# A change to a kernel

A Trainium2 kernel in raw Bass. Each change is traced through the code before it is run; then its result is given, and at the end why.

## The inputs

From the reference program:

~~~python
kernel_name = 'mk_decoder_preln_d1_seqx_r8_1812f3'
~~~

The reference program's inputs, by name, type and shape:

~~~text
x: float32 [8, 128, 512]
ctx_4096: float32 [8, 128, 512]
pos_BxS2: int32 [8, 128]
mask_BxSxS2_ik0: int32 [8, 128, 128]
L0_attn_Wq: float32 [512, 512]
L0_attn_Wk: float32 [512, 128]
L0_attn_Wv: float32 [512, 128]
L0_attn_Wo: float32 [512, 512]
L0_xattn_Wq: float32 [512, 4096]
L0_xattn_Wk: float32 [512, 1024]
L0_xattn_Wv: float32 [512, 1024]
L0_xattn_Wo: float32 [4096, 512]
L0_ffn_router_weight: float32 [64, 512]
L0_ffn_router_bias: float32 [64]
L0_ffn_expert_bias: float32 [64, 512]
~~~

## The kernel

This version passes the check below. Parts that the changes do not touch are left out, as marked.

~~~python
from contextlib import ExitStack
import math
import concourse.bass as bass
from concourse import mybir
F32 = mybir.dt.float32
F32R = mybir.dt.float32r
I32 = mybir.dt.int32
U32 = mybir.dt.uint32
ALU = mybir.AluOpType
ACT = mybir.ActivationFunctionType
AX = mybir.AxisListType
P = 128
NB = 8
E = 512
EC = E // P
NU = 8
UH = 4
NG = 8
# ... lines 19 to 27 left out
NE = 64
# ... lines 29 to 32 left out
def decoder(nc, x, ctx, pos, mask, wq_s, wk_s, wv_s, wo_s, wq_x, wk_x, wv_x, wo_x,
# ... lines 34 to 36 left out
    with ExitStack() as whole:
        def sem(name):
            return whole.enter_context(nc.semaphore(name))
        def keep(name, shape, dt=F32):
            return whole.enter_context(nc.sbuf_tensor(name, shape, dt))
# ... lines 42 to 60 left out
        first = ExitStack()
        def one(name, shape, dt=F32):
            return first.enter_context(nc.sbuf_tensor(name, shape, dt))
# ... lines 64 to 96 left out
        first.close()
        second = ExitStack()
        def two(name, shape, dt=F32):
            return second.enter_context(nc.sbuf_tensor(name, shape, dt))
# ... lines 101 to 118 left out
        def three(name, shape, dt=F32):
            return third.enter_context(nc.sbuf_tensor(name, shape, dt))
        xn3 = three("xn3", [P, NB, E])
        xn3T = three("xn3T", [P, EC, NB * P])
        rw = three("rw", [NE, E])
        rwT = three("rwT", [P, EC, NE])
        rb_row = three("rb_row", [P, NE])
        eb = three("eb", [P, E])
        lg = three("lg", [P, NB, NE])
# ... lines 128 to 130 left out
        lsh = three("lsh", [P, NB, NE])
        lex = three("lex", [P, NB, NE])
        lsc = three("lsc", [P, NB, NE])
        top = three("top", [P, NB, TOP])
        cut = three("cut", [P, NB, NE])
        wd = three("wd", [P, NB, NE])
        wsum = three("wsum", [P, NB])
        wdT = three("wdT", [P, NB * P])
# ... lines 139 to 150 left out
        vz_zero, rest_zero = sem("vz_zero"), sem("rest_zero")
# ... lines 152 to 162 left out
        s_ready, masked, exp_done, rsum_ready = sem("s_ready"), sem("masked"), sem("exp_done"), sem("rsum_ready")
        v_hs, v_ls, pT_ls = sem("v_hs"), sem("v_ls"), sem("pT_ls")
        prob_ready, pT_ps, pT_ready, av_done = sem("prob_ready"), sem("pT_ps"), sem("pT_ready"), sem("av_done")
        xn2_ready, xn2T_ps, xn2T_hs, xn2T_ls = sem("xn2_ready"), sem("xn2T_ps"), sem("xn2T_hs"), sem("xn2T_ls")
        tab_ps, tab_ready, bias_ready = sem("tab_ps"), sem("tab_ready"), sem("bias_ready")
        qp_done, rope_ab, q_ready = sem("qp_done"), sem("rope_ab"), sem("q_ready")
# ... lines 169 to 174 left out
        ONE, STORE_ONE = 1, 16
# ... lines 176 to 198 left out
        SELF_W, KEY_W, VALUE_W = 3, 7, 11
        POOL_W = (3, 5, 7)
        places = [ring[:, 0:2, :], ring[:, 2:4, :], vx[:].rearrange("p (i n) -> p i n", i=2), kxT[:], kxr[:],
                  wo1[:, 0:2, :], wo1[:, 2:4, :]]
        def wait_for_split(engine, n):
            by_pool = len([k for k in POOL_W if k < n])
# ... lines 205 to 212 left out
        def _(sp):
# ... lines 214 to 282 left out
            sp.wait_ge(qp_done, ONE + NG * 8)
            sp.wait_ge(rope_ab, ONE + NG * 8)
            sp.dma_start(rw[:], router_w).then_inc(ffn_in, 16)
            sp.dma_start(eb[0:NE, :], expert_b).then_inc(ffn_in, 16)
            sp.dma_start(rb_row[:], router_b.rearrange("(o n) -> o n", o=1).to_broadcast([P, NE]))\
# ... lines 288 to 293 left out
        def _(pool):
            for started in (qr_ready, kxr_ready, kTz_hs, prob_ready, q_ready, ring_l):
                pool.sem_inc(started, ONE)
            pool.dma_start(posi[:], pos).then_inc(pos_in, 16)
            pool.dma_start(rope_s[:], c_rope_self).then_inc(small_in, 16)
            pool.dma_start(rows[:], c_rows).then_inc(small_in, 16)
            pool.dma_start(causal[:], c_causal).then_inc(small_in, 16)
            nc.gpsimd.memset(vz[:], 0.0).then_inc(vz_zero, 1)
            pool.wait_ge(pos_ready, 1)
            for b in range(NB):
                pool.indirect_dma_start(out=rope_x[:, b, :], out_offset=None, in_=c_rope_cross,
                                        in_offset=bass.IndirectOffsetOnAxis(ap=posu[:, b:b + 1], axis=0))\
                    .then_inc(gathered, 16)
            def normalise(i, n, read):
                pool.wait_ge(pT_ps, ONE + read)
                for half, h in HALVES:
                    pool.wait_ge(rsum_ready, ONE + 2 * n + half + 1)
                    nc.gpsimd.tensor_tensor(probs[:, i, h], exps[:, i, h],
                                            rsums[:, i, h].unsqueeze(2).to_broadcast([P, UH // 2, P]), ALU.mult)\
                        .then_inc(prob_ready, 1)
            def query_sum(r):
                pool.wait_ge(qab_done, ONE + r + 1)
                pool.wait_ge(qT_ps, ONE + r)
                by_group = "p (g j d) -> p g j d"
                nc.gpsimd.tensor_tensor(qr[:].rearrange("p (j g d) -> p g j d", j=GH, g=NG),
                                        qa[:].rearrange(by_group, g=NG, j=GH), qb[:].rearrange(by_group, g=NG, j=GH),
                                        ALU.add).then_inc(qr_ready, 1)
            def spread_keys_high(r):
                pool.wait_ge(kT_hs, ONE + r + 1)
                pool.wait_ge(s_ready, ONE + r * NU)
                nc.gpsimd.tensor_tensor(kTz_h[:], as_read(kT_h[:]).unsqueeze(1).to_broadcast([P, NG, P]),
                                        rows[:].unsqueeze(2).to_broadcast([P, NG, P]), ALU.mult).then_inc(kTz_hs, 1)
            def cross_key_sum(r, i):
                pool.wait_ge(kxab_done, ONE + 2 * r + i + 1)
                pool.wait_ge(kxT_ps, ONE + 2 * r)
                nc.gpsimd.tensor_tensor(kxr[:, i], kxa[:], kxb[:], ALU.add).then_inc(kxr_ready, 1)
            def self_slot(r, u, last):
                n = r * NU + u
                if u == 6 and not last:
                    spread_keys_high(r + 1)
                if not last or u + 1 < NU:
                    normalise((u + 1) % 2, n + 1, n)
                if u < 2:
                    cross_key_sum(r, u)
                if u == 2 and not last:
                    query_sum(r + 1)
            def split_pool(ks):
                for k in ks:
                    pool.wait_ge(weight_h, k + 1)
                    high, part = weights1[k][0:2]
                    nc.gpsimd.tensor_tensor(part, loaded(k), as_read(high), ALU.subtract).then_inc(pool_weight_l, 1)
            pool.wait_ge(small_in, 48)
            query_sum(0)
# ... lines 347 to 354 stand in the diff
                self_slot(r + 1, 0, False)
            def split_low(g, i, u):
                piece = ring[:, u % RING, :]
                pool.wait_ge(ring_h, ONE + g * 8 + u + 1)
                if u < GH:
                    to, high = wq_l[:, u].rearrange("p c n -> p (c n)"), wq_h[:, u].rearrange("p c n -> p (c n)")
                else:
                    to, high = wo_l[:, i, u - GH, :], wo_h[:, i, u - GH, :]
                nc.gpsimd.tensor_tensor(to, piece, as_read(high), ALU.subtract).then_inc(ring_l, 1)
            for u in range(1, NU):
                self_slot(NB - 1, u, True)
                if u in (3, 4, 5, 6):
                    split_low(0, 0, u - 3)
            pool.wait_ge(x1_ready, ONE + NB)
            def rotary_sum(m, half, head, i):
                pool.wait_ge(rope_ab, ONE + m + 1)
                nc.gpsimd.tensor_tensor(Q[:, head, half * HALF_TOK:(half + 1) * HALF_TOK], ra[:, i], rb[:, i],
                                        ALU.add).then_inc(q_ready, 1)
            for m in range(LEAD):
                rotary_sum(m, *PIECES[m], m % 2)
                if m in (4, 5):
                    normalise(m - 4, CROSS0 + m - 4, CROSS0 + m - 5)
                if m >= 3:
                    split_low(0, 0, GH + m - 3)
            def group(g, i, last):
                for b in range(NB):
                    n = CROSS0 + g * NU + b
                    if not last:
                        split_low(g + 1, 1 - i, b)
                    if b + 2 < NB or not last:
                        normalise(b % 2, n + 2, n + 1)
                    ahead, k = piece_at(b)
                    if not (ahead and last):
# ... lines 388 to 393 stand in the diff
            group(NG - 2, 0, False)
            group(NG - 1, 1, True)
        @block.scalar
        def _(act):
            for started in (v_hs, xnT_hs, cxT_hs, v_taken, v_ready, vx_ready, qT_hs, kT_hs, kxT_ready, exp_done, pT_ready,
                            at_ready, oT_hs, ring_h):
                act.sem_inc(started, ONE)
            def spread_of(first_row, end_row, measured):
                act.wait_ge(mv_done, measured)
                nc.scalar.activation(spread[:, first_row:end_row], mean_var[:, first_row:end_row, 1], ACT.Sqrt,
                                     bias=eps[:, 0:1]).then_inc(spread_done, 1)
            loads = [0]
            def load_table(function):
                n = loads[0]
                loads[0] += 1
                nc.scalar.activation(unused[:, n:n + 1], eps[:], function)
            def exponentials(i, n, used):
                act.wait_ge(prob_ready, ONE + 2 * used)
                for half, heads in HALVES:
                    act.wait_ge(masked, ONE + 2 * n + half + 1)
                    for h in range(heads.start, heads.stop):
                        last = nc.scalar.activation(exps[:, i, h, :], neg_scores[:, i, h, :], ACT.Exp,
                                                    bias=neg_max[:, i, h:h + 1], scale=-1.0,
                                                    accum_out=sums[:, i, h:h + 1])
                    last.then_inc(exp_done, 1)
            def take_probsT(i, n, used, ps):
                act.wait_ge(pT_ps, ONE + n + 1)
                act.wait_ge(av_done, ONE + used)
                nc.scalar.copy(probsT[:, i], ps[:].rearrange("p (h q) -> p h q", h=UH)).then_inc(pT_ready, 1)
            def split_high1(ks):
                for k in ks:
                    act.wait_ge(weight_in[k], 16 * len(weights1[k][2]))
                    nc.scalar.copy(weights1[k][0], loaded(k)).then_inc(weight_h, 1)
            def take_xnT(r):
                act.wait_ge(xnT_ps, ONE + r + 1)
                act.wait_ge(kv_ps, ONE + r)
                nc.scalar.copy(xnT_h[:], bank[7][:].rearrange("p (c t) -> p c t", c=EC)).then_inc(xnT_hs, 1)
            def take_v(r):
                act.wait_ge(kv_ps, ONE + r + 1)
                act.wait_ge(kab_done, ONE + r + 1)
                act.wait_ge(v_ready, ONE + r)
                nc.scalar.copy(vs[:], bank[6][:, P:2 * P]).then_inc(v_taken, 1)
            def place_v(r):
                act.wait_ge(v_taken, ONE + r + 1)
                act.wait_ge(av_done, ONE + r * NU)
                nc.scalar.copy(vz[:].rearrange("p (g c) -> p g c", c=VZ)[:, :, 0:SD],
                               vs[:].rearrange("p (g d) -> p g d", d=SD)).then_inc(v_ready, 1)
            def take_kT(r):
                act.wait_ge(kT_ps, ONE + r + 1)
                act.wait_ge(kTz_hs, ONE + r)
                nc.scalar.copy(kT_h[:], bank[6][:, 0:P]).then_inc(kT_hs, 1)
# ... lines 445 to 452 left out
            def take_kxT(r, i):
                act.wait_ge(kxT_ps, ONE + 2 * r + i + 1)
                wait_for_split(act, VALUE_W)
# ... lines 456 to 461 left out
            def take_attention(r):
                act.wait_ge(av_done, ONE + r * NU + NU)
                act.wait_ge(o_ps, ONE + r)
                nc.scalar.copy(atT[:], bank[4][:].rearrange("p (j t) -> p j t", j=GH)).then_inc(at_ready, 1)
            def self_slot(r, u, last):
                n = r * NU + u
                take_probsT(u % 2, n, r * NU + max(u - 1, 0), bank[2 + u % 2])
                if u == 6 and not last:
                    take_qT(r + 1)
                if u == 7:
                    take_attention(r)
                if not last or u + 1 < NU:
                    exponentials((u + 1) % 2, n + 1, n)
                if u == 1 and not last:
                    take_xnT(r + 1)
                if u == 3:
                    if not last:
                        take_v(r + 1)
                    take_kxT(r, 0)
                if u == 4:
                    if not last:
                        take_kT(r + 1)
                    take_vx(r, 0)
                if u == 5:
                    take_kxT(r, 1)
                if u == 6:
                    take_vx(r, 1)
                if u == 7 and not last:
                    place_v(r + 1)
                    take_cxT(r + 1)
            act.wait_ge(eps_set, 1)
            load_table(ACT.Sqrt)
            spread_of(0, 1, 1)
            take_cxT(0)
            split_high1(range(0, 2))
            take_xnT(0)
            split_high1(range(2, 5))
            take_v(0)
            take_kT(0)
            spread_of(1, NB, NB)
            load_table(ACT.Exp)
            take_qT(0)
            act.wait_ge(vz_zero, 1)
            place_v(0)
            split_high1(range(5, 7))
            exponentials(0, 0, 0)
            split_high1(range(7, 9))
            self_slot(0, 0, False)
            split_high1(range(9, 11))
            with act.Fori(0, NB - 1) as r:
# ... lines 512 to 520 stand in the diff
                    if not first_group:
                        act.wait_ge(qp_done, ONE + g * 8 - 8 + 5 + u)
                else:
                    to = wo_h[:, i, u - GH, :]
                    if not first_group:
                        act.wait_ge(y_done, ONE + g * NU - NU)
                nc.scalar.copy(to, piece).then_inc(ring_h, 1)
            def values_high(g, i):
                act.wait_ge(kv_in, 32 * (g + 1))
                nc.scalar.copy(v_h[:, i], v_in[:]).then_inc(v_hs, 1)
            def take_xn2T(b):
                act.wait_ge(xn2T_ps, b + 1)
                nc.scalar.copy(xn2T_h[:, :, b * P:(b + 1) * P],
                               bank[TURN_BANK[b]][:].rearrange("p (c t) -> p c t", c=EC)).then_inc(xn2T_hs, 1)
            for u in range(1, NU):
                self_slot(NB - 1, u, True)
                if u == 1:
                    load_table(ACT.Sqrt)
                    spread_of(0, NB - 1, 2 * NB - 1)
                    load_table(ACT.Exp)
                    act.wait_ge(kv_ps, ONE + NB)
                    act.wait_ge(kx_ps, ONE + 2 * NB)
                if u in TURN_ROW:
                    take_xn2T(TURN_ROW[u])
                if u in TABLE_ROWS:
                    a, z = TABLE_ROWS[u]
                    act.wait_ge(tab_ps, z // 2)
# ... lines 548 to 554 stand in the diff
            load_table(ACT.Exp)
# ... lines 556 to 566 stand in the diff
                for b in range(*BATCHES[k]):
                    act.wait_ge(xn3T_ps, b + 1)
                    nc.scalar.copy(xn3T[:, :, b * P:(b + 1) * P],
                                   bank[b % 2][:].rearrange("p (c t) -> p c t", c=EC)).then_inc(xn3T_ready, 1)
            def router_exponentials(k):
                a, z = BATCHES[k]
                act.wait_ge(lsh_ready, k + 1)
                nc.scalar.activation(lex[:, a:z, :], lsh[:, a:z, :], ACT.Exp).then_inc(lex_done, 1)
            def copy_weights(k):
                a, z = BATCHES[k]
                act.wait_ge(wdT_ps, k + 1)
                nc.scalar.copy(wdT[0:NE, a * P:z * P], bank[4][0:NE, 0:(z - a) * P]).then_inc(wdT_ready, 1)
            def group(g, i, last):
                for b in range(NB):
                    n = CROSS0 + g * NU + b
                    act.wait_ge(pT_ps, ONE + n + 1)
                    act.wait_ge(av_done, ONE + n)
                    nc.scalar.copy(pT_h[:], bank[4][:].rearrange("p (h q) -> p h q", h=UH)).then_inc(pT_ready, 1)
                    act.wait_ge(av_done, ONE + n + 1)
                    act.wait_ge(y_done, ONE + g * NU + b)
                    nc.scalar.copy(oT_h[:], bank[6][:].rearrange("p (h q) -> p h q", h=GH)).then_inc(oT_hs, 1)
                    if last and b == 4:
                        copy_rows(0)
                    if b + 2 < NB or not last:
                        exponentials(b % 2, n + 2, n + 1)
                    if not last:
                        split_high(g + 1, 1 - i, b)
                        if b == 3:
                            act.wait_ge(av_done, ONE + CROSS0 + g * NU)
                            values_high(g + 1, 1 - i)
                        continue
                    if b == 2:
                        act.wait_ge(rwT_ps, 1)
                        nc.scalar.copy(rwT[:], bank[5][:, 0:EC * NE].rearrange("p (c n) -> p c n", c=EC))\
                            .then_inc(rwT_ready, 1)
                    if b in (3, 6):
                        spread_of(*BATCHES[b // 3 - 1], 2 * NB + b)
                        load_table(ACT.Exp)
                    if b == 5:
                        router_exponentials(0)
                    if b == 7:
                        copy_rows(1)
                        router_exponentials(1)
                        copy_weights(0)
            with act.Fori(0, NG // 2 - 1) as g2:
                for i in range(2):
                    group(g2 * 2 + i, i, False)
            group(NG - 2, 0, False)
            group(NG - 1, 1, True)
            load_table(ACT.Sqrt)
# ... lines 617 to 623 left out
        def _(dve):
            for started in (v_ls, pT_ls, xn_ready, xnT_ls, cxT_ls, qab_done, kab_done, kr_ready, kxab_done, kT_ls, kTz_ls, qT_ls,
                            masked, rsum_ready, x1_ready, rope_ab, oT_ls, acc_done):
# ... lines 627 to 668 left out
            def split_low1(ks):
                for k in ks:
                    if k in POOL_W:
                        continue
                    dve.wait_ge(weight_h, k + 1)
                    high, part = weights1[k][0:2]
                    low(part, loaded(k), high).then_inc(weight_l, 1)
# ... lines 676 to 681 left out
            def low_cxT(r):
                dve.wait_ge(cxT_hs, ONE + r + 1)
                low(cxT_l[:], bank[5][:].rearrange("p (c t) -> p c t", c=EC), cxT_h[:]).then_inc(cxT_ls, 1)
            def rotate_q(r):
                dve.wait_ge(q_ps, ONE + r + 1)
                dve.wait_ge(qr_ready, ONE + r)
                rotate(qa[:], qb[:], bank[7][:], E // SD, SD, rope_s[:, 0:SD], rope_s[:, SD:SD + 8],
                       rope_s[:, SD + 8:2 * SD]).then_inc(qab_done, 1)
            def rotate_k(r):
                dve.wait_ge(kv_ps, ONE + r + 1)
                dve.wait_ge(kr_ready, ONE + r)
                rotate(ka[:], kb[:], bank[6][:, 0:P], NG, SD, rope_s[:, 0:SD], rope_s[:, SD:SD + 8],
                       rope_s[:, SD + 8:2 * SD]).then_inc(kab_done, 1)
                dve.wait_ge(kab_done, ONE + r + 1)
                dve.wait_ge(kT_ps, ONE + r)
                nc.vector.tensor_tensor(kr[:], ka[:], kb[:], ALU.add).then_inc(kr_ready, 1)
            def rotate_kx(r, i):
                dve.wait_ge(kx_ps, ONE + 2 * r + i + 1)
                dve.wait_ge(kxr_ready, ONE + 2 * r + i)
                tab = row(rope_x, r)
                rotate(kxa[:], kxb[:], bank[5 + i][:], 4, XD, tab[:, 0:128], tab[:, 192:256], tab[:, 128:192])\
                    .then_inc(kxab_done, 1)
            def low_kT(r):
                dve.wait_ge(kT_hs, ONE + r + 1)
                dve.wait_ge(kTz_ls, ONE + r)
                low(kT_l[:], bank[6][:, 0:P], kT_h[:]).then_inc(kT_ls, 1)
            def spread_keys_low(r):
                dve.wait_ge(kT_ls, ONE + r + 1)
                dve.wait_ge(s_ready, ONE + r * NU)
                nc.vector.tensor_tensor(kTz_l[:], kT_l[:].unsqueeze(1).to_broadcast([P, NG, P]),
                                        rows[:].unsqueeze(2).to_broadcast([P, NG, P]), ALU.mult).then_inc(kTz_ls, 1)
            def low_qT(r):
                dve.wait_ge(qT_hs, ONE + r + 1)
                low(qT_l[:], bank[7][:].rearrange("p (j t) -> p j t", j=GH), qT_h[:]).then_inc(qT_ls, 1)
            def add_attention(r):
                dve.wait_ge(o_ps, ONE + r + 1)
                nc.vector.tensor_tensor(row(X, r), bank[7][:], row(X, r), ALU.add).then_inc(x1_ready, 1)
                dve.wait_ge(x1_ready, ONE + r + 1)
                dve.sem_inc(dve_passed)
                statistics(r, r + NB)
            def self_slot(r, u, last, first=False):
                n = r * NU + u
                if not last or u + 1 < NU:
                    mask_scores((u + 1) % 2, n + 1, n, bank[(u + 1) % 2], causal[:], SELF_SCALE)
                if u == 0 and not first:
                    add_attention(r - 1)
                if u == 1 and not last:
                    norm_row(r + 1)
                if u == 6 and not last:
                    spread_keys_low(r + 1)
# ... lines 732 to 737 stand in the diff
                    if u == 1:
                        low_xnT(r + 1)
                    if u == 2:
                        rotate_q(r + 1)
                    if u == 3:
                        rotate_k(r + 1)
                    if u == 4:
                        low_kT(r + 1)
                    if u == 7:
                        low_cxT(r + 1)
            dve.wait_ge(pos_in, 16)
            nc.vector.tensor_scalar(posf[:], posi[:], 0.0, float(MAXPOS), ALU.is_lt, ALU.mult).then_inc(pos_a, 1)
            dve.wait_ge(pos_a, 1)
            nc.vector.tensor_tensor(posn[:], posi[:], posf[:], ALU.add).then_inc(pos_b, 1)
            dve.wait_ge(pos_b, 1)
            nc.vector.tensor_scalar(posu[:], posn[:], 0.0, float(MAXPOS - 1), ALU.max, ALU.min).then_inc(pos_ready, 1)
            def first_statistics(rows):
                for b in rows:
                    dve.wait_ge(x_in[b], 16)
                    nc.vector.bn_stats(stats[:, b, :], X[:, b, :]).then_inc(stats_done, 1)
                dve.wait_ge(stats_done, rows[-1] + 1)
                for b in rows:
                    nc.vector.bn_aggr(mean_var[:, b, :], stats[:, b, :]).then_inc(mv_done, 1)
                dve.wait_ge(mv_done, rows[-1] + 1)
            first_statistics(range(0, 1))
            invert_spread(0, 0, 1)
            norm_row(0)
            low_cxT(0)
            split_low1(range(0, 2))
            low_xnT(0)
            split_low1(range(2, 3))
            first_statistics(range(1, NB // 2))
            dve.wait_ge(small_in, 48)
            rotate_q(0)
            rotate_k(0)
            first_statistics(range(NB // 2, NB))
            low_kT(0)
            spread_keys_low(0)
            low_qT(0)
            invert_spread(1, 1, NB)
            split_low1(range(3, 5))
            mask_scores(0, 0, 0, bank[0], causal[:], SELF_SCALE)
            split_low1(range(5, 7))
# ... lines 781 to 787 stand in the diff
                self_slot(r + 1, 0, False)
            def norm2(b):
                if b >= 2:
                    dve.wait_ge(xn2T_ps, b - 1)
                normed(xn2[:, b % 2], b).then_inc(xn2_ready, 1)
            def low_xn2T(b):
                dve.wait_ge(xn2T_hs, b + 1)
                t = slice(b * P, (b + 1) * P)
                low(xn2T_l[:, :, t], bank[TURN_BANK[b]][:].rearrange("p (c t) -> p c t", c=EC), xn2T_h[:, :, t])\
                    .then_inc(xn2T_ls, 1)
            for u in range(1, NU):
                self_slot(NB - 1, u, True)
                if u == 1:
                    dve.wait_ge(qr_ready, ONE + NB)
                    dve.wait_ge(kx_ps, ONE + 2 * NB)
                    invert_spread(2, 0, NB - 1)
                    norm2(0)
                if u in TURN_ROW:
                    norm2(TURN_ROW[u] + 1)
                    low_xn2T(TURN_ROW[u])
            low_xn2T(6)
            add_attention(NB - 1)
            dve.wait_ge(kv_stored, STORE_ONE + 32 * NB)
            dve.wait_ge(tab_ready, NB // 2)
            def rotate_piece(m, half, i, summed):
                dve.wait_ge(qp_done, ONE + m + 1)
                dve.wait_ge(q_ready, ONE + summed)
                t = slice(half * HALF_TOK, (half + 1) * HALF_TOK)
                lo, hi = slice(0, XD // 2), slice(XD // 2, XD)
                nc.vector.tensor_tensor(ra[:, i], bank[i][:], cosT[:, t], ALU.mult)
                nc.vector.tensor_tensor(rb[lo, i], bank[i][hi, :], sinT[hi, t], ALU.mult)
                nc.vector.tensor_tensor(rb[hi, i], bank[i][lo, :], sinT[lo, t], ALU.mult).then_inc(rope_ab, 1)
            def values_low(g, i):
                dve.wait_ge(v_hs, ONE + g + 1)
                low(v_l[:, i], v_in[:], v_h[:, i]).then_inc(v_ls, 1)
            for m in range(LEAD):
                rotate_piece(m, PIECES[m][0], m % 2, max(m - 1, 0))
                if m == 1:
                    invert_spread(3, NB - 1, NB)
                    norm2(NB - 1)
                    low_xn2T(NB - 1)
                if m == 3:
                    values_low(0, 0)
                if m == 0:
                    dve.wait_ge(mask_in, 16)
                    nc.vector.tensor_scalar(bias[:], maski, 0.0, NEG, ALU.is_equal, ALU.mult).then_inc(bias_ready, 1)
                    dve.wait_ge(bias_ready, 1)
                if m in (4, 5):
                    u = m - 4
                    mask_scores(u, CROSS0 + u, CROSS0 + u - 1, bank[2 + u], bias[:, u, :], CROSS_SCALE)
                    invert_sums(u, CROSS0 + u)
# ... lines 839 to 847 left out
            def route_logits(k):
                a, z = BATCHES[k]
                wide = [P, z - a, NE]
                dve.wait_ge(lg_ps, k + 1)
                step(nc.vector.tensor_tensor(lg[:, a:z], bank[5][:, a * NE:z * NE].rearrange("p (b n) -> p b n", n=NE),
# ... lines 853 to 856 left out
            def route_scores(k):
                a, z = BATCHES[k]
                wide = [P, z - a, NE]
# ... lines 860 to 870 left out
                    last = nc.vector.match_replace(out=cut[:, b, :], in_to_replace=top[:, b, :],
                                                   in_values=lsc[:, b, :], imm_value=-1.0)
                step(last)
                nc.vector.scalar_tensor_tensor(out=wd[:, a:z], in0=cut[:, a:z], scalar=0.0, in1=lsc[:, a:z],
                                               op0=ALU.is_lt, op1=ALU.mult).then_inc(wd_ready, 1)
                dve.wait_ge(wd_ready, k + 1)
                step(nc.vector.tensor_reduce(wsum[:, a:z], wd[:, a:z], AX.X, ALU.add))
            def add_own(k):
                for b in range(*BATCHES[k]):
                    last = nc.vector.scalar_tensor_tensor(out=X[:, b, :], in0=xn3[:, b, :], scalar=wsum[:, b:b + 1],
                                                          in1=X[:, b, :], op0=ALU.mult, op1=ALU.add)
                step(last)
            def finish(k):
                for b in range(*BATCHES[k]):
                    dve.wait_ge(mix_ps, b + 1)
                    if k < 2:
                        nc.vector.tensor_tensor(X[:, b, :], bank[MIX_BANK[b]][:], X[:, b, :], ALU.add)\
                            .then_inc(fin_ready, 1)
                    else:
                        nc.vector.scalar_tensor_tensor(out=X[:, b, :], in0=xn3[:, b, :], scalar=wsum[:, b:b + 1],
                                                       in1=bank[MIX_BANK[b]][:], op0=ALU.mult, op1=ALU.add)\
                            .then_inc(fin_ready, 1)
            def add_output(g, b):
                dve.wait_ge(y_done, ONE + g * NU + b + 1)
                dve.wait_ge(acc_done, ONE + g * NU + b)
                nc.vector.tensor_tensor(X[:, b, :], bank[7][:], X[:, b, :], ALU.add).then_inc(acc_done, 1)
            def last_output(b):
                add_output(NG - 1, b)
                dve.wait_ge(acc_done, ONE + (NG - 1) * NU + b + 1)
                statistics(b, 2 * NB + b)
            def group(g, i, last):
                for b in range(NB):
                    n = CROSS0 + g * NU + b
                    dve.wait_ge(pT_ready, ONE + n + 1)
                    dve.wait_ge(av_done, ONE + n)
                    low(pT_l[:], bank[4][:].rearrange("p (h q) -> p h q", h=UH), pT_h[:]).then_inc(pT_ls, 1)
                    if b + 2 < NB or not last:
                        mask_scores(b % 2, n + 2, n + 1, bank[2 + b % 2], bias[:, (b + 2) % NB, :], CROSS_SCALE)
                    if last and b:
                        last_output(b - 1)
                    dve.wait_ge(oT_hs, ONE + g * NU + b + 1)
                    dve.wait_ge(y_done, ONE + g * NU + b)
                    low(oT_l[:], bank[6][:].rearrange("p (h q) -> p h q", h=GH), oT_h[:]).then_inc(oT_ls, 1)
                    ahead, k = piece_at(b)
                    if not (ahead and last):
                        m = g * 8 + LEAD + b
                        rotate_piece(m, PIECES[k][0], (LEAD + b) % 2, m - 1)
                    if b + 2 < NB or not last:
                        invert_sums(b % 2, n + 2)
                    if b == 3 and not last:
                        values_low(g + 1, 1 - i)
# ... lines 922 to 932 stand in the diff
                        add_own(0)
                    if last and b == 6:
                        route_top(0)
                        norm_rows(1)
                    if last and b == 7:
                        route_logits(1)
                        route_scores(1)
                    if not last:
                        add_output(g, b)
            with dve.Fori(0, NG // 2 - 1) as g2:
                for i in range(2):
                    group(g2 * 2 + i, i, False)
            group(NG - 2, 0, False)
            group(NG - 1, 1, True)
            last_output(NB - 1)
            norm_rows(2)
            route_top(1)
            add_own(1)
            finish(0)
            route_logits(2)
            route_scores(2)
            route_top(2)
            finish(1)
            finish(2)
        @block.tensor
        def _(pe):
            for started in (xnT_ps, cxT_ps, q_ps, kv_ps, kx_ps, vx_ps, qT_ps, kT_ps, kxT_ps, o_ps, s_ready, pT_ps,
                            av_done, qp_done, y_done):
                pe.sem_inc(started, ONE)
            def transpose_chunks(ps, src, n=4):
                for c in range(n):
                    last = nc.tensor.transpose(ps[:, c * P:(c + 1) * P], src[:, c * P:(c + 1) * P], ident[:])
                return last
            def product(ps, lhsT, rhs):
                for c in range(EC):
                    last = nc.tensor.matmul(ps, lhsT(c), rhs(c), start=(c == 0), stop=(c == EC - 1))
                return last
            def product3(ps, terms, first=True, final=True):
                for t, (a_h, a_l, b_h, b_l) in enumerate(terms):
                    nc.tensor.matmul(ps, a_h, b_l, start=(first and t == 0), stop=False)
                    nc.tensor.matmul(ps, a_h, b_h, start=False, stop=False)
                    last = nc.tensor.matmul(ps, a_l, b_h, start=False, stop=(final and t == len(terms) - 1))
                return last
            def transpose_probs(i, n, ps):
                pe.wait_ge(prob_ready, ONE + 2 * n + 2)
                for h in range(UH):
                    last = nc.tensor.transpose(ps[:, h * P:(h + 1) * P], probs[:, i, h, :], ident[:])
                last.then_inc(pT_ps, 1)
            def turn_context(r):
                pe.wait_ge(ctx_in_, 16 * r + 16)
                pe.wait_ge(vx_ready, ONE + 2 * r)
# ... lines 984 to 1014 left out
            def make_vx(r, i, part=range(EC)):
                if i == 0:
                    wait_for_split(pe, VALUE_W)
# ... lines 1018 to 1021 left out
                last = product3(bank[5][:], [(cxT_h[:, c, :], cxT_l[:, c, :], wv2_h[:, c, n], wv2_l[:, c, n])
                                             for c in part], first=(part[0] == 0), final=(part[-1] == EC - 1))
# ... lines 1024 to 1107 left out
            wait_for_split(pe, KEY_W)
# ... lines 1109 to 1148 left out
            def make_piece(m, g, half, head, i, rotated, part=range(EC)):
                pe.wait_ge(ring_l, ONE + g * 8 + head + 1)
                pe.wait_ge(rope_ab, ONE + rotated)
                t = slice(half * HALF_TOK, (half + 1) * HALF_TOK)
                last = product3(bank[i][:], [(wq_h[:, head, c, :], wq_l[:, head, c, :], xn2T_h[:, c, t],
                                              xn2T_l[:, c, t]) for c in part],
                                first=(part[0] == 0), final=(part[-1] == EC - 1))
                if part[-1] == EC - 1:
                    last.then_inc(qp_done, 1)
# ... lines 1158 to 1179 left out
            def logits(k):
                for b in range(*BATCHES[k]):
                    pe.wait_ge(xn3T_ready, b + 1)
                    last = product(bank[5][:, b * NE:(b + 1) * NE], lambda c: xn3T[:, c, b * P:(b + 1) * P],
                                   lambda c: rwT[:, c, :])
                last.then_inc(lg_ps, 1)
            def turn_weights(k):
# ... lines 1187 to 1190 left out
                for b in range(a, z):
                    last = nc.tensor.transpose(bank[4][0:NE, (b - a) * P:(b - a + 1) * P], wd[:, b, :], ident[:])
# ... lines 1193 to 1195 left out
            def mix(k):
                pe.wait_ge(wdT_ready, k + 1)
                for b in range(*BATCHES[k]):
                    if b in (3, 4, 5):
                        pe.wait_ge(fin_ready, b - 2)
                    nc.tensor.matmul(bank[MIX_BANK[b]][:], wdT[:, b * P:(b + 1) * P], eb[:], start=(k < 2),
# ... lines 1202 to 1211 left out
                    last = nc.tensor.matmul(bank[7][:], oT_l[:, h, :], wo_h[:, i, h, :], start=False,
                                            stop=(h == GH - 1))
                last.then_inc(y_done, 1)
            def group(g, i, last_group):
                for b in range(NB):
                    n = CROSS0 + g * NU + b
                    pe.wait_ge(pT_ready, ONE + n)
                    transpose_probs(b % 2, n, bank[4])
                    if b + 2 < NB:
                        cross_scores(n + 2, g, b + 2, i)
                    elif not last_group:
                        cross_scores(n + 2, g + 1, b + 2 - NB, 1 - i)
                    if last_group and b:
                        cross_output(g, i, b - 1)
                    ahead, k = piece_at(b)
                    made = not (ahead and last_group)
                    m = g * 8 + LEAD + b
                    if made:
                        half, head = PIECES[k]
                        make_piece(m, g + ahead, half, head, (LEAD + b) % 2, m - 1, range(0, 1))
                    pe.wait_ge(pT_ready, ONE + n + 1)
                    pe.wait_ge(v_ls, ONE + g + 1)
                    pe.wait_ge(oT_ls, ONE + g * NU + b)
                    nc.tensor.matmul(bank[6][:], v_h[:, i, b, :], pT_h[:], start=True, stop=False)
                    nc.tensor.matmul(bank[6][:], v_l[:, i, b, :], pT_h[:], start=False, stop=False)
                    pe.wait_ge(pT_ls, ONE + (n - CROSS0) + 1)
                    nc.tensor.matmul(bank[6][:], v_h[:, i, b, :], pT_l[:], start=False, stop=True)\
                        .then_inc(av_done, 1)
                    if made:
                        make_piece(m, g + ahead, half, head, (LEAD + b) % 2, m - 1, range(1, EC))
                    if last_group and b == 2:
                        pe.wait_ge(ffn_in, 48)
                        for c in range(EC):
                            last = nc.tensor.transpose(bank[5][:, c * NE:(c + 1) * NE], rw[:, c * P:(c + 1) * P],
                                                       ident[0:NE, 0:NE])
                        last.then_inc(rwT_ps, 1)
                    if last_group and b == 4:
                        turn_rows(0)
                    if last_group and b == 5:
                        pe.wait_ge(rwT_ready, 1)
                        logits(0)
                    if last_group and b == 7:
                        turn_rows(1)
                        logits(1)
                    if not last_group:
                        cross_output(g, i, b)
            with pe.Fori(0, NG // 2 - 1) as g2:
                for i in range(2):
                    group(g2 * 2 + i, i, False)
            group(NG - 2, 0, False)
# ... lines 1262 to 1268 stand in the diff
            turn_rows(2)
            turn_weights(1)
            logits(2)
            place_residual(7)
            mix(1)
            turn_weights(2)
            mix(2)
def constants():
    import numpy as np
    f = np.float32
    steps = np.arange(P, dtype=f)
    inv = (f(1) / f(500000.0) ** (np.arange(0, SD, 2, dtype=f) / f(SD))).astype(f)
    angle = (steps[:, None] * inv[None, :]).astype(f)
    c, s = np.cos(angle), np.sin(angle)
    rope_self = np.concatenate([c, c, -s, s], 1).astype(f)
    inv = (f(1) / f(10000.0) ** (np.arange(0, XD, 2, dtype=f) / f(XD))).astype(f)
    angle = (np.arange(MAXPOS, dtype=f)[:, None] * inv[None, :]).astype(f)
    c, s = np.cos(angle), np.sin(angle)
    rope_cross = np.concatenate([c, c, s, -s], 1).astype(f)
    causal = np.where(np.triu(np.ones((P, P), bool), 1), f(NEG), f(0)).astype(f)
    rows = (np.arange(P)[:, None] // SD == np.arange(NG)[None, :]).astype(f)
    return {"c_ident": np.eye(P, dtype=f), "c_causal": causal, "c_rope_self": rope_self,
            "c_rope_cross": rope_cross, "c_rows": rows}
_INS = ["x", "ctx_4096", "pos_BxS2", "mask_BxSxS2_ik0", "L0_attn_Wq", "L0_attn_Wk", "L0_attn_Wv", "L0_attn_Wo",
        "L0_xattn_Wq", "L0_xattn_Wk", "L0_xattn_Wv", "L0_xattn_Wo", "L0_ffn_router_weight", "L0_ffn_router_bias",
        "L0_ffn_expert_bias"]
def kernel(**inputs):
    import numpy as _np
    import concourse.bacc as _bacc
    from concourse import mybir as _mybir
    from concourse.bass_utils import run_bass_kernel_spmd as _run
    nc = _bacc.Bacc("TRN2", target_bir_lowering=False, num_devices=1)
    arrays, args = {}, []
    for name, a in [(n, inputs[n]) for n in _INS] + list(constants().items()):
        a = _np.ascontiguousarray(_np.transpose(a) if name == "pos_BxS2" else a)
        arrays[f"in_{name}"] = a
        args.append(nc.dram_tensor(f"in_{name}", a.shape, _mybir.dt.from_np(a.dtype), kind="ExternalInput").ap())
    args.append(nc.dram_tensor("out_0", (NB, P, E), F32, kind="ExternalOutput").ap())
    decoder(nc, *args)
    r = _run(nc, [arrays], core_ids=[0])
    return r.results[0]["out_0"]
~~~

## The check

Each version is built for the chip and then run in the instruction-level simulator with its race detector on. The run must end, and the outputs must be finite and agree with the reference within bounds. A version can fail by a data race, a semaphore race, a deadlock, NaN or inf, wrong values, a read of memory that it has not written, or a refusal by the build. The simulator fills memory that was never written with NaN and refuses most reads of bytes that still belong to an earlier tile. The race detector takes semaphore waits and drains, with what follows from them, as order. Queue order serves between TensorE's matmuls and transposes, except in the row-tile case below; on another engine it does not order a compute instruction's write after an earlier compute instruction's read, whatever the distance. It also counts as data races, when nothing orders them, two engines on one PSUM bank and 32-partition quadrant, reads included; two matmuls from different row tiles of one tiling mode into one bank and quadrant; and two Pool instructions in which different Q7 cores both read or both write the same 16 partitions, the cores being counted from each operand's start partition. A wait on an engine's compute instruction covers its earlier compute instructions. Most reads of SBUF or PSUM bytes last written under another tensor's name are refused, padding included.

## Change 1, to the kernel above

~~~diff
--- before.py
+++ after.py
@@ -347,8 +347,8 @@
             spread_keys_high(0)
             split_pool(POOL_W[0:2])
             normalise(0, 0, 0)
+            split_pool(POOL_W[2:3])
             self_slot(0, 0, False)
-            split_pool(POOL_W[2:3])
             with pool.Fori(0, NB - 1) as r:
                 for u in range(1, NU):
                     self_slot(r, u, False)
@@ -388,6 +388,14 @@
                         half, head = PIECES[k]
                         pool.wait_ge(s_ready, ONE + CROSS0 + (g + ahead - 1) * NU + half * 4 + 4)
                         rotary_sum(g * 8 + LEAD + b, half, head, (LEAD + b) % 2)
+                    if last and b == 2:
+                        pool.wait_ge(qp_done, ONE + NG * 8)
+                        pool.wait_ge(rope_ab, ONE + NG * 8)
+                        pool.wait_ge(prob_ready, ONE + 2 * (n + 3))
+                        nc.gpsimd.memset(wdT[NE:P, :], 0.0).then_inc(rest_zero, 1)
+                        pool.wait_ge(rest_zero, 1)
+                        nc.gpsimd.memset(eb[NE:P, :], 0.0).then_inc(rest_zero, 1)
+                        pool.wait_ge(rest_zero, 2)
             with pool.Fori(0, NG // 2 - 1) as g2:
                 for i in range(2):
                     group(g2 * 2 + i, i, False)
@@ -512,9 +520,8 @@
                 for u in range(1, NU):
                     self_slot(r, u, False)
                 self_slot(r + 1, 0, False)
-            def split_high(g, i, u):
+            def split_high(g, i, u, first_group=False):
                 piece = ring[:, u % RING, :]
-                first_group = isinstance(g, int) and g == 0
                 act.wait_ge(ring_in[u % RING], 32 * g + 16 * (u // RING + 1))
                 if u < GH:
                     to = wq_h[:, u].rearrange("p c n -> p (c n)")
@@ -548,7 +555,7 @@
                     nc.scalar.copy(table[:, :, a * P:z * P], bank[6][:].rearrange("p (i t) -> p i t", i=2))\
                         .then_inc(tab_ready, 1)
                 if u in (3, 4, 5, 6):
-                    split_high(0, 0, u - 3)
+                    split_high(0, 0, u - 3, True)
             take_xn2T(6)
             load_table(ACT.Sqrt)
             spread_of(NB - 1, NB, 2 * NB)
@@ -556,11 +563,11 @@
             act.wait_ge(x1_ready, ONE + NB)
             act.wait_ge(kv_stored, STORE_ONE + 32 * NB)
             for u in range(GH, GH + 2):
-                split_high(0, 0, u)
+                split_high(0, 0, u, True)
             take_xn2T(NB - 1)
             values_high(0, 0)
             for u in range(GH + 2, 8):
-                split_high(0, 0, u)
+                split_high(0, 0, u, True)
             for u in range(2):
                 exponentials(u, CROSS0 + u, CROSS0 + u - 1)
             def copy_rows(k):
@@ -732,6 +739,8 @@
                     low_qT(r + 1)
                 if not last or u + 1 < NU:
                     invert_sums((u + 1) % 2, n + 1)
+                if first:
+                    split_low1(range(KEY_W, VALUE_W))
                 if u < 2:
                     rotate_kx(r, u)
                 if not last:
@@ -781,7 +790,6 @@
             invert_sums(0, 0)
             dve.wait_ge(gathered, 16 * NB)
             self_slot(0, 0, False, first=True)
-            split_low1(range(7, 11))
             with dve.Fori(0, NB - 1) as r:
                 for u in range(1, NU):
                     self_slot(r, u, False)
@@ -922,11 +930,8 @@
                     if last and b == 3:
                         dve.wait_ge(qp_done, ONE + NG * 8)
                         norm_rows(0)
-                    if last and b == 4:
+                    if last and b == 5:
                         dve.wait_ge(ffn_in, 48)
-                        nc.vector.memset(wdT[NE:P, :], 0.0)
-                        nc.vector.memset(eb[NE:P, :], 0.0).then_inc(rest_zero, 1)
-                    if last and b == 5:
                         route_logits(0)
                         route_scores(0)
                     if last and b == 7:
@@ -1262,7 +1267,7 @@
             group(NG - 1, 1, True)
             cross_output(NG - 1, 1, NB - 1)
             turn_weights(0)
-            pe.wait_ge(rest_zero, 1)
+            pe.wait_ge(rest_zero, 2)
             mix(0)
             pe.wait_ge(acc_done, ONE + NG * NU)
             place_residual(6)
~~~

### Trace

1. The hunks, in order.
 - Pool: `split_pool(POOL_W[2:3])` (k = 7) moves ahead of `self_slot(0, 0, False)`; it touches `weight_h` and `pool_weight_l`.
 - Pool `group`: at `last and b == 2`, three waits, then memsets of `wdT[NE:P]` and `eb[NE:P]`, each incrementing `rest_zero`, with self-waits at 1 and 2.
 - ACT: `split_high` takes `first_group` as a parameter, and the static g = 0 calls pass True (three hunks).
 - DVE: `split_low1(range(7, 11))` moves from after the first slot to inside it, ahead of `rotate_kx(0, 0)` (two hunks).
 - DVE `group`: the memsets at b == 4 go, and `ffn_in` 48 is now waited at b == 5.
 - PE: the wait on `rest_zero` goes from 1 to 2.

2. Pool split of weight 7. It waits `weight_h >= 8`. ACT issues `split_high1` for 0..1, 2..4, 5..6, then `exponentials(0, 0, 0)`, then 7..8. Could Pool now block ACT before its eighth copy? `exponentials(0,0,0)` waits `prob_ready, ONE + 0`, met by the starting increment, and `masked` ONE+1 and ONE+2, from DVE `mask_scores(0, 0, 0, ...)`. DVE ahead of that needs `weight_h` up to 5 and Pool's earlier work only. Pool issues `normalise(0, 0, 0)` before the moved split, so PE's first `transpose_probs` is also fed. No cycle appears. The place waits of the SP loads are left out; nothing visible moves on SP.

3. DVE split in the first slot. k = 7 is skipped, and k = 8, 9, 10 wait `weight_h` 9, 10, 11. ACT gives 9 in `split_high1(range(7, 9))` and 10, 11 after its `self_slot(0, 0, False)`. That slot consists of `take_probsT` (needs `pT_ps` ONE+1) and `exponentials(1, 1, 0)` (needs `masked` ONE+3 and ONE+4). DVE issues `mask_scores(1, 1, 0, ...)` first in its slot, before the split. `pT_ps` needs `prob_ready` ONE+2, which needs `invert_sums(0, 0)`, also earlier. DVE's own `invert_sums(1, 1)` precedes the split and already depends on ACT's exponentials of row 1, so ACT has only the copies of 9 and 10 left before 11 is reached. What comes later on DVE, `rotate_kx(0, 0)`, is not needed by ACT for those copies. The order of `weight_l` increments stays 0, 1, 2, 4, 6, 8, 9, 10, so the counts in `wait_for_split` keep their meaning.

4. Could the earlier writes or later reads clash on staging memory? `places` includes `kxr`, which `cross_key_sum(0, 0)` overwrites. It waits `kxab_done` ONE+1, now given only after splits 8..10, and Pool's own split 7 also comes first; a same-engine read before a write could matter if weight 7 sat in `kxr`. The seven places and `split_high1` up to 10 suggest k = 7 reuses the first ring place, but `loaded` is left out. Moving both reads earlier adds no visible overlap. `take_kxT` keeps `wait_for_split(act, VALUE_W)`.

5. `first` is True only in the static DVE call. `self_slot(r + 1, 0, False)` inside the loop leaves it False, so the split is not repeated.

6. `split_high`. Before, `first_group` was true for integer g == 0. The g = 0 calls are `split_high(0, 0, u - 3)` for u 3..6, then 4, 5, then 6, 7; all eight now pass True. In `group`, `split_high(g + 1, 1 - i, b)` gives g of at least 1, so False is what it had before. A missed True would wait `qp_done` at ONE - 8 + 5 + u or `y_done` at ONE - 8; none is missed.

7. Pool memsets, progress. In the last group g = 7, b = 2, n = CROSS0 + 58. `normalise(0, n + 2, n + 1)` has just been issued, and brings `prob_ready` to ONE + 2(n + 3): two increments for each of rows 0..n+2. The wait equals that total, so it is reachable. `qp_done` ONE+64 and `rope_ab` ONE+64 come from the last piece. `split_low(0, 0, GH + m - 3)` has to reach u = 7, so LEAD is 7, and piece m = 63 falls at b = 0. Pool has issued its sum for 63 at b = 0. PE and DVE finish piece 63 needing probabilities of rows already normalised. At b = 3 PE needs rows up to n + 1, normalised earlier. Pool's hold closes no cycle.

8. Memory under `wdT` and `eb`. They are in `third`, laid over tensors whose list is left out. Is a late reader of the old tensor left uncovered? PE's reads of `wq_h`, `wq_l`, `xn2T_h`, `xn2T_l` end with `qp_done` 65. DVE's reads of `cosT`, `sinT` and writes of `ra`, `rb` end with `rope_ab` 65. Pool's own earlier reads are the subtle ones: queue order does not order a write after an earlier read. The wait on `prob_ready`, whose last increment comes from a later Pool instruction, covers them. ACT's part, such as high copies, reaches Pool through `ring_h` or through PE. SP already places `eb[0:NE]` and `rw` under just the `qp_done` and `rope_ab` waits in view.

9. Pool cores. The memsets start at partition 64, so core 0 writes 64-79, while in `normalise` core 4 writes those. The Trainium skill's GPSIMD reference says consecutive Pool instructions are no barrier between cores. Before the first memset stands the `prob_ready` self-wait; between them `rest_zero` 1; after them `rest_zero` 2, before the split, normalise or group work of b = 3. Both directions are closed. GpSimd may write SBUF, and start partition 64 with 64 rows is plain.

10. Who writes what PE reads in `mix`. `wdT[0:NE]` comes from ACT by `wdT_ready`; `wdT[NE:P]` and `eb[NE:P]` from Pool by `rest_zero` 2; `eb[0:NE]` by DMA, and PE waits `ffn_in` 48 at b == 2. The partition halves are disjoint, so Pool needs no `ffn_in`. `rest_zero` has one incrementing engine, in waited order, so value 2 has one meaning.

11. The removed DVE block carried `ffn_in` 48, needed by `route_logits(0)` for `rb_row`. It now stands directly before that call at b == 5. `norm_rows(0)` at b == 3 keeps its own `qp_done` wait, and the removed memsets did not enter `step`.

12. Weighing: no certain fault appears. The riskiest new access is `nc.gpsimd.memset(wdT[NE:P, :], 0.0)`, both for the old tensor beneath it and for the core shift; `pool.wait_ge(prob_ready, ONE + 2 * (n + 3))` with the `qp_done` and `rope_ab` waits closes it. Residual doubt lies in the unprinted overlay and SP load waits. The forecast is that the version passes.

Verdict before the run: it passes the check (chance of passing: 86 in 100).

### Result

The version passed the check.

## Why change 1 passed

A near version failed with a data race:

~~~text
RaceCondition: Serialization hazard (Pool instruction with Q7 core 4 writing SBUF partitions 64-79 then Pool instruction with Q7 core 0 writing SBUF partitions 64-79): the earlier instruction is Pool instruction #431 and engine Pool is only synchronized with Pool instructions through #427 when the current instruction issues; two Q7 cores both reading, or both writing, the same 16 SBUF partitions at the same time can corrupt data and hang the Pool engine (seen on trn2 hardware). Make the Pool engine wait for the earlier instruction's completion before it issues the current one.
Earlier instruction:
[cut]
~~~

From that version to this one:

~~~diff
--- before.py
+++ after.py
@@ -392,6 +392,9 @@
                         pool.wait_ge(qp_done, ONE + NG * 8)
                         pool.wait_ge(rope_ab, ONE + NG * 8)
-                        nc.gpsimd.memset(wdT[NE:P, :], 0.0)
+                        pool.wait_ge(prob_ready, ONE + 2 * (n + 3))
+                        nc.gpsimd.memset(wdT[NE:P, :], 0.0).then_inc(rest_zero, 1)
+                        pool.wait_ge(rest_zero, 1)
                         nc.gpsimd.memset(eb[NE:P, :], 0.0).then_inc(rest_zero, 1)
+                        pool.wait_ge(rest_zero, 2)
             with pool.Fori(0, NG // 2 - 1) as g2:
                 for i in range(2):
@@ -1265,5 +1268,5 @@
             cross_output(NG - 1, 1, NB - 1)
             turn_weights(0)
-            pe.wait_ge(rest_zero, 1)
+            pe.wait_ge(rest_zero, 2)
             mix(0)
             pe.wait_ge(acc_done, ONE + NG * NU)
~~~

The place most easily broken is the `wdT[NE:P, :]` memset in the last group at b == 2. It starts at partition 64, so core 0 writes partitions 64-79. `normalise(b % 2, n + 2, n + 1)` comes earlier on Pool and works on all 128 partitions, so there core 4 writes 64-79. The settled rule is that cores are counted from the operand's start partition. The message forbids two cores writing the same 16 partitions unsynchronized, and the GPSIMD page says consecutive Pool instructions are no barrier.

The near version had only the `qp_done` and `rope_ab` waits there. Its message names core 4 and then core 0 on 64-79: earlier instruction #431, synchronization only through #427. The pair is likely a `normalise` product and the `wdT` memset.

Here `pool.wait_ge(prob_ready, ONE + 2 * (n + 3))` equals the starting ONE plus two increments for each of rows 0 to n + 2, so both new products must have completed. `pool.wait_ge(rest_zero, 1)` orders the two memsets. `pool.wait_ge(rest_zero, 2)` keeps the `normalise` of b == 3 behind the second. PE waits for `rest_zero` 2, since each memset now increments, so `mix(0)` sees partitions NE to P of both `wdT` and `eb` zeroed. That each of these other waits is needed was not run separately.

The trace in hindsight. The forecast was right. Step 9 decided it, finding the core shift and the waits on both sides of the memsets. One phrase in it is false: "before the split, normalise or group work of b = 3". In the last group no split follows, because `split_low` stands under `if not last`; the next Pool compute is `normalise`. The recounts hold: n = CROSS0 + 58, piece 63 at b = 0, `qp_done` and `rope_ab` 65, eight True calls. Steps 2, 4 and 8 rested on left-out lines: the SP loads, `loaded`, and the tensors beneath `third`. Step 4's "suggest k = 7 reuses the first ring place" was a guess. The pass settles for the checker that this run has no race or deadlock from the moved splits or the overlay; it settles nothing about the chip.

To carry over. When a Pool instruction starting at partition 64 is put behind Pool work starting at 0, check that Pool waits for the completion of the last such instruction before it, and that later Pool work starting at 0 waits for it in turn.
